# Graph layer: edge aggregation, linear attention and routed expert mixture

A Trainium2 kernel in raw Bass, and a series of changes to it. Each change is traced through the code, then its result is given.

The kernel runs in stages: `normalize` builds a half-precision table and the edge lists, `aggregate` sums gathered rows per node tile and computes attention, `fold` prepares weights, and `mix` and `experts` route each node through expert layers. In `aggregate`, 441 edge entries run in 7 chunks of 63, interleaved with 7 node tiles per chunk. For each entry GpSimd gathers rows into a ring, VectorE builds a selection matrix in `picks`, TensorE multiplies the two into PSUM (`ag`) and the matrix by ones into `dg`, and VectorE adds the results to `K.acc` and `K.deg`. Within a stage engines are ordered by explicit semaphores, whose counts in `aggregate` are computed from the entry, tile or chunk number, and each stage's `Memory.clear` frees its semaphores and ends in an all-engine barrier.

## The inputs

The reference program's inputs, by name, type and shape:

~~~text
x: float32 [6250, 512]
src: int32 [100000]
dst: int32 [100000]
L0_gnn_W_self: float32 [512, 512]
L0_gnn_W_neigh: float32 [512, 512]
L0_gnn_bias: float32 [512]
L0_gnn_gamma: float32 [512]
L0_gnn_beta: float32 [512]
L0_mix_norm_gamma: float32 [512]
L0_mix_w_qkv: float32 [1536, 512]
L0_mix_w_out: float32 [512, 512]
L0_mix_out_gamma: float32 [512]
L0_ffn_Wg: float32 [512, 8]
L0_ffn_bg: float32 [8]
L0_ffn_W1: float32 [8, 512, 256]
L0_ffn_b1: float32 [8, 256]
L0_ffn_W2: float32 [8, 256, 512]
L0_ffn_b2: float32 [8, 512]
~~~

## The kernel

This version passes the check below. Parts that the changes do not touch are left out, as marked.

~~~python
from contextlib import ExitStack
import numpy as np
import concourse.bass as bass
import concourse.mybir as mybir
F32, F16, I32 = mybir.dt.float32, mybir.dt.float16, mybir.dt.int32
ALU = mybir.AluOpType
ACT = mybir.ActivationFunctionType
AX = mybir.AxisListType
MAX_ALL = bass.bass_isa.ReduceOp.max
P = 128
N_NODES, DIM = 6250, 512
N_EDGES = 100000
HEADS, HEAD_DIM = 8, 64
PAIRS = HEADS // 2
EXPERTS, HIDDEN = 8, 256
EPS = 1e-5
TILES = -(-N_NODES // P)
ROWS = TILES * P
CHUNK = 7
CHUNKS = TILES // CHUNK
KC = DIM // P
GROUP = 2
GROUPS = -(-N_EDGES // (GROUP * P)) + 1
G_PART = 98
G_BLOCKS = GROUPS // G_PART
ENTRIES = 441
EDGE_COLS = GROUP * (GROUPS + 1)
PER_CHUNK = ENTRIES // CHUNKS
PER_STEP = 8
RING = 3
XS = 2048.0
BIG = 1e30
X1W = 528
BUCKET = ROWS
XT = ROWS // P + EXPERTS - 1
UNROLL = 8
ROUNDS = 44
assert CHUNKS * CHUNK == TILES and G_PART * G_BLOCKS == GROUPS and PER_CHUNK * CHUNKS == ENTRIES
assert GROUPS + TILES - 1 <= ENTRIES
class Names:
    pass
class Memory:
    def __init__(self, nc, ctx, stage):
        self.nc, self.ctx, self.stage, self.named = nc, ctx, stage, []
        ctx.callback(self.clear)
    def clear(self):
        if self.named:
            self.nc.clear_and_free_semaphores(self.named)
            self.nc.all_engine_barrier()
    def sb(self, name, shape, dtype=F32):
        return self.ctx.enter_context(self.nc.sbuf_tensor(f"{self.stage}_{name}", shape, dtype))
    def ps(self, name, shape, dtype=F32):
        return self.ctx.enter_context(self.nc.psum_tensor(f"{self.stage}_{name}", shape, dtype))
    def sem(self, name):
        self.named.append(self.nc.alloc_semaphore(name=f"{self.stage}_{name}"))
        return self.named[-1]
    def sems(self, name, n):
        return [self.sem(f"{name}{i}") for i in range(n)]
def flat(ap):
    return ap.rearrange("p a b -> p (a b)")
def bcast(ap, n):
    return ap.unsqueeze(2).to_broadcast([ap.shape[0], ap.shape[1], n])
def wait_past(eng, sem, count):
    if not (isinstance(count, int) and count <= 0):
        eng.wait_ge(sem, count)
def chunks(eng, body):
    body(0)
    with eng.Fori(1, CHUNKS) as c:
        body(c)
def in_turn(eng, total, unroll, lag, body):
    for t in range(unroll):
        body(t, t)
    with eng.Fori(1, total // unroll) as c:
        for i in range(unroll):
            body(unroll * c + i, i)
    for t in range(total, total + lag):
        body(t, t % unroll)
def stage(total, t, lag):
    at = t - lag
    return at if not isinstance(t, int) or 0 <= at < total else None
def count_before(t, i):
    return t if i == 0 else t - 1
class Chain:
    def __init__(self, eng, sem, n, t):
        self.eng, self.sem, self.n, self.t, self.k = eng, sem, n, t, 0
    def __call__(self, ins):
        self.k += 1
        assert self.k <= self.n
        ins.then_inc(self.sem, 1)
        self.eng.wait_ge(self.sem, self.n * self.t + self.k)
def power_of_two(dve, link, out, biggest, one_over, tmp_i):
    link(dve.tensor_scalar(out, biggest, 1e-30, None, ALU.max))
    link(dve.tensor_scalar(tmp_i, out.bitcast(I32), 0x7F800000, None, ALU.bitwise_and))
    link(dve.tensor_scalar(one_over, tmp_i.bitcast(F32), 2.0 ** -14, None, ALU.mult))
    link(dve.reciprocal(out, one_over))
def entry_groups(dve, link, K, begun, holds):
    for b in range(G_BLOCKS):
        link(dve.tensor_scalar(begun[:, :], K.pos[0:G_PART, 0:ENTRIES], K.gstart[:, b:b + 1], None, ALU.is_ge))
        ins = dve.scalar_tensor_tensor(out=holds[:, b, :], in0=K.pos[0:G_PART, 0:ENTRIES], scalar=K.gend[:, b:b + 1],
                                       in1=begun[:, :], op0=ALU.is_lt, op1=ALU.mult)
        if b < G_BLOCKS - 1:
            link(ins)
    return ins
def entry_sums(pe, K, psum_e, holds):
    for r in range(3):
        for b in range(G_BLOCKS):
            mm = pe.matmul(psum_e[r][:, 0:ENTRIES], K.lhs[:, r, b:b + 1], holds[:, b, :],
                           start=(b == 0), stop=(b == G_BLOCKS - 1))
    return mm
def entry_values(dve, link, K, psum_e, wrow):
    link(dve.tensor_scalar(K.ent[:, 0, 0:ENTRIES], psum_e[0][:, 0:ENTRIES], float(GROUPS), float(GROUP), ALU.add, ALU.mult))
    link(dve.tensor_tensor(wrow[:, :], psum_e[2][:, 0:ENTRIES], K.pos[0:1, 0:ENTRIES], ALU.mult))
    link(dve.tensor_tensor(K.ent[:, 1, 0:ENTRIES], psum_e[1][:, 0:ENTRIES], wrow[:, :], ALU.add))
def normalize(nc, K, D):
    with ExitStack() as ctx:
# ... lines 116 to 127 left out
        sd_all = m.sb("sd_all", [P, TILES])
        staged = 3 * KC
        wq = flat(K.acc[:, 0:staged, :]).rearrange("p (a b) -> p a b", a=KC)
        gam = m.sb("gam", [P, KC])
        wmax = m.sb("wmax", [P, 1])
        wall = m.sb("wall", [P, 1])
        wscale = m.sb("wscale", [P, 1])
        wbits = m.sb("wbits", [P, 1], I32)
        unscale = m.sb("unscale", [P, 1])
        dst_i = m.sb("dst_i", [P, EDGE_COLS], I32)
        dst_g = m.sb("dst_g", [G_PART, G_BLOCKS, GROUP * P], I32)
        gwin = m.sb("gwin", [G_PART, 2, G_BLOCKS], I32)
        gcount = m.sb("gcount", [G_PART, G_BLOCKS])
        glast = m.sb("glast", [G_PART, G_BLOCKS])
        before = m.sb("before", [G_PART, G_BLOCKS])
        begun = m.sb("begun", [G_PART, ENTRIES])
        holds = m.sb("holds", [G_PART, G_BLOCKS, ENTRIES])
        wrow = m.sb("wrow", [1, ENTRIES])
        oob = m.sb("oob", [P, (EXPERTS * BUCKET + P) // P], I32)
# ... lines 147 to 155 left out
        cnt_ok, prefix_ok, holds_ok, ent_ok = m.sem("cnt_ok"), m.sem("prefix_ok"), m.sem("holds_ok"), m.sem("ent_ok")
        var2_ok, sd2_ok = m.sem("var2_ok"), m.sem("sd2_ok")
        block = ctx.enter_context(nc.Block())
        @block.sync
        def _(sp):
            for i in range(CHUNK):
                sp.dma_start(x[:, i, :], D["x"][i * P:(i + 1) * P, :]).then_inc(x_in[i], 16)
            sp.dma_start(dst_g[:, :, :], D["dst_groups"]).then_inc(e_in, 16)
            sp.dma_start(dst_i[:, :], D["dst"]).then_inc(e_in, 16)
            sp.dma_start(K.src[:, :], D["src"]).then_inc(e_in, 16)
            sp.dma_start(wq[:, :, :], D["wqkv"]).then_inc(w_in, 16)
            sp.dma_start(gam[:, :], D["norm_gamma"]).then_inc(w_in, 16)
            def store(c, i):
                sp.wait_ge(lo_ok, CHUNK * c + i + 1)
                sp.dma_start(D["table"][bass.ds((CHUNK * c + i) * P, P), :],
                             flat(halves[:, i, :, :])).then_inc(stored[i], 16)
            with sp.Fori(0, CHUNKS - 1) as c:
                for i in range(CHUNK):
                    sp.wait_ge(x_free, CHUNK * c + i + 1)
# ... lines 175 to 184 left out
        def _(pool):
# ... lines 186 to 203 left out
            pool.iota(K.node[:, :], [[0, 1]], base=0, channel_multiplier=1,
                      allow_small_or_imprecise_dtypes=True).then_inc(made, 1)
            pool.memset(K.deg[:, :], 0.0).then_inc(made, 1)
            pool.memset(K.kmax[:, :], -BIG).then_inc(made, 1)
            pool.memset(K.m_old[:, :], -BIG).then_inc(made, 1)
# ... lines 209 to 211 left out
            for t in range(staged, TILES):
                pool.memset(K.acc[:, t, :], 0.0).then_inc(made, 1)
            pool.wait_ge(split_ok, 1)
            for t in range(staged):
                pool.memset(K.acc[:, t, :], 0.0).then_inc(made, 1)
        @block.scalar
        def _(act):
            def tiles(c):
                act.wait_ge(veps_ok, c + 1)
                act.activation(sd[:, :], veps[:, :], ACT.Sqrt).then_inc(sd_ok, 1)
                act.wait_ge(scale_ok, c + 1)
                for i in range(CHUNK):
# ... lines 224 to 226 left out
                    act.wait_ge(x_free, CHUNK * c + i + 1)
                    act.copy(halves[:, i, 0, :], xn[:, i, :]).then_inc(hi_ok, 1)
            chunks(act, tiles)
            act.wait_ge(var2_ok, 1)
# ... lines 231 to 242 left out
        def _(dve):
            done = [0]
            def link(ins):
                done[0] += 1
                ins.then_inc(link_ok, 1)
                dve.wait_ge(link_ok, done[0])
            def edge_tables():
                dve.wait_ge(e_in, 48)
                dve.wait_ge(made, 11)
                link(dve.tensor_copy(K.dst[:, :], dst_i[:, :]))
                link(dve.memset(K.ent[:, :, :], 0))
                link(dve.tensor_reduce(gwin[:, 0, :], dst_g[:, :, :], AX.X, ALU.min))
                link(dve.tensor_reduce(gwin[:, 1, :], dst_g[:, :, :], AX.X, ALU.max))
                link(dve.tensor_scalar(gwin[:, :, :], gwin[:, :, :], 7, None, ALU.arith_shift_right))
                link(dve.tensor_copy(K.gfirst[:, :], gwin[:, 0, :]))
                link(dve.tensor_copy(glast[:, :], gwin[:, 1, :]))
                link(dve.tensor_tensor(gcount[:, :], glast[:, :], K.gfirst[:, :], ALU.subtract))
                dve.tensor_scalar(gcount[:, :], gcount[:, :], 1.0, None, ALU.add).then_inc(cnt_ok, 1)
                dve.wait_ge(prefix_ok, 1)
                link(dve.memset(before[:, 0:1], 0.0))
# ... lines 263 to 280 left out
            def weights_max():
                dve.wait_ge(w_in, 32)
                for k in range(KC):
                    link(dve.tensor_scalar(wq[:, k, :], wq[:, k, :], gam[:, k:k + 1], None, ALU.mult))
                dve.tensor_reduce(wmax[:, :], flat(wq[:, :, :]), AX.X, ALU.max,
                                  apply_absolute_value=True).then_inc(wmax_ok, 1)
            def weights_split():
                dve.wait_ge(wall_ok, 1)
                power_of_two(dve, link, wscale[:, :], wall[:, :], unscale[:, :], wbits[:, :])
                link(dve.tensor_scalar(flat(K.wq_hi[:, :, :]), flat(wq[:, :, :]), wscale[:, :], None, ALU.mult))
                dve.scalar_tensor_tensor(out=flat(K.wq_lo[:, :, :]), in0=flat(wq[:, :, :]), scalar=wscale[:, :],
                                         in1=flat(K.wq_hi[:, :, :]), op0=ALU.mult, op1=ALU.subtract).then_inc(split_ok, 1)
            def tiles(c):
                for i in range(CHUNK):
# ... lines 295 to 313 left out
                for i in range(CHUNK):
                    dve.wait_ge(hi_ok, CHUNK * c + i + 1)
                    dve.tensor_tensor(halves[:, i, 1, :], xn[:, i, :], halves[:, i, 0, :],
                                      ALU.subtract).then_inc(lo_ok, 1)
            weights_max()
            chunks(dve, tiles)
# ... lines 320 to 331 left out
def aggregate(nc, K, D):
    with ExitStack() as ctx:
# ... lines 334 to 341 left out
        q_top = m.sb("q_top", [P, HEADS])
        q_sum = m.sb("q_sum", [P, HEADS])
        kbuf = m.sb("kbuf", [P, CHUNK, DIM])
        vbuf = m.sb("vbuf", [P, CHUNK, PAIRS, P + 1])
        rq, pad_bias = m.sb("rq", [P, CHUNK]), m.sb("pad_bias", [P, CHUNK])
        rq_ok = m.sem("rq_ok")
        m_new = m.sb("m_new", [P, PAIRS])
        m_step = m.sb("m_step", [P, PAIRS])
        decay = m.sb("decay", [P, PAIRS])
        diag = m.sb("diag", [P, PAIRS, P])
        ag = [m.ps(f"ag{i}", [P, DIM]) for i in range(2)]
        dg = m.ps("dg", [P, 512])
        bank_a, bank_b = m.ps("bank_a", [P, DIM]), m.ps("bank_b", [P, DIM])
        tp = m.ps("tp", [P, 2 * KC, P], F16)
        ct = [m.ps(f"ct{i}", [P, 2, P + 1]) for i in range(2)]
        gathered, col_ok, picks_ok, ag_ok, acc_ok = (m.sem(s) for s in (
            "gathered_x", "col_ok", "picks_ok", "ag_ok", "acc_ok"))
        g_in = K.g_in
        spare = m.sem("spare")
        xr_in, tp_ok, xt_ok = m.sem("xr_in"), m.sem("tp_ok"), m.sem("xt_ok")
        q_ok, k_ok, v_ok = m.sem("q_ok"), m.sem("k_ok"), m.sem("v_ok")
        q_sub, q_exp_ok, q_chain, q_done, q_st = (m.sem(s) for s in ("q_sub", "q_exp_ok", "q_chain", "q_done", "q_st"))
        k_in, v_in, kmax_ok = m.sem("k_in"), m.sem("v_in"), m.sem("kmax_ok")
        ones_ok, kt_ok, m_chain, diag_ok, mb_ok = (m.sem(s) for s in ("ones_ok", "kt_ok", "m_chain", "diag_ok", "mb_ok"))
        decay_ok, k_less, k_exp, ct_ok, ct_done = (m.sem(s) for s in ("decay_ok", "k_less", "k_exp", "ct_ok", "ct_done"))
        block = ctx.enter_context(nc.Block())
        @block.sync
        def _(sp):
            def chunk(c):
                for i in range(CHUNK):
                    t = CHUNK * c + i
                    wait_past(sp, tp_ok, t)
                    sp.dma_start(flat(xrow[:, :, :]), D["table"][bass.ds(t * P, P), :]).then_inc(xr_in, 16)
                    if i > 0:
                        sp.wait_ge(q_done, t)
                        sp.dma_start(D["q"][bass.ds((t - 1) * P, P), :], flat(q[:, :, :])).then_inc(q_st, 16)
                sp.wait_ge(q_done, CHUNK * c + CHUNK)
                sp.dma_start(D["q"][bass.ds((CHUNK * c + CHUNK - 1) * P, P), :], flat(q[:, :, :])).then_inc(q_st, 16)
            chunks(sp, chunk)
            sp.wait_ge(q_st, 16 * TILES)
        @block.gpsimd
        def _(pool):
            pool.memset(vbuf[:, :, :, P:P + 1], 1.0).then_inc(ones_ok, 1)
            def chunk(c):
                for e in range(PER_CHUNK):
                    n, slot = PER_CHUNK * c + e, e % RING
                    group = pool.value_load(K.ent[0:1, 0, bass.ds(n, 1)], min_val=0, max_val=EDGE_COLS - GROUP)
                    wait_past(pool, ag_ok, n - RING + 1)
                    pool.tensor_copy(cols[:, slot, :], K.src[:, bass.ds(group, GROUP)]).then_inc(col_ok, 1)
                    pool.wait_ge(col_ok, n + 1)
                    pool.sem_inc(spare, 1)
                    for u in range(GROUP):
                        pool.indirect_dma_start(rows[:, slot, u, :], None, D["table"],
                                                bass.IndirectOffsetOnAxis(ap=cols[:, slot, u:u + 1], axis=0)
                                                ).then_inc(g_in[slot], 16)
            chunks(pool, chunk)
        @block.tensor
        def _(pe):
            def entry(c, e):
                n, slot = PER_CHUNK * c + e, e % RING
                pe.wait_ge(g_in[slot], 16 * GROUP * (PER_CHUNK // RING * c + e // RING + 1))
                pe.wait_ge(picks_ok, n + 1)
                wait_past(pe, acc_ok, n if e == 0 else n - 1)
                for u in range(GROUP):
                    for h in range(2):
                        pe.matmul(ag[e % 2][:, :], picks[:, slot, u, :], rows[:, slot, u, h * DIM:(h + 1) * DIM],
                                  start=(u == 0 and h == 0), stop=(u == GROUP - 1 and h == 1))
                for u in range(GROUP):
                    mm = pe.matmul(dg[:, e % 2:e % 2 + 1], picks[:, slot, u, :], K.ones16[:, :],
                                   start=(u == 0), stop=(u == GROUP - 1))
                mm.then_inc(ag_ok, 1)
            def project(bank, part):
                w = slice(part * DIM, (part + 1) * DIM)
                todo = [(a, b, k) for k in range(KC) for a, b in ((0, K.wq_hi), (0, K.wq_lo), (KC, K.wq_hi))]
                for j, (a, b, k) in enumerate(todo):
                    mm = pe.matmul(bank[:, :], x_t[:, a + k, :], b[:, k, w], start=(j == 0), stop=(j == len(todo) - 1))
                return mm
            def chunk(c):
                for i in range(CHUNK):
                    t, e0 = CHUNK * c + i, PER_STEP * i
                    pe.wait_ge(xr_in, 16 * (t + 1))
                    wait_past(pe, xt_ok, t)
                    for k in range(2 * KC):
                        mm = pe.transpose(tp[:, k, :], xrow[:, k, :], K.ident16[:, :])
                    mm.then_inc(tp_ok, 1)
                    entry(c, e0)
                    entry(c, e0 + 1)
                    pe.wait_ge(xt_ok, t + 1)
                    if i > 0:
                        pe.wait_ge(v_in, t)
                    else:
                        wait_past(pe, v_in, t)
                        wait_past(pe, m_chain, c * 3)
                    project(bank_a, 0).then_inc(q_ok, 1)
                    entry(c, e0 + 2)
                    entry(c, e0 + 3)
                    wait_past(pe, k_in, t)
                    if i == 0:
                        wait_past(pe, k_less, CHUNK * c)
                    project(bank_b, 1).then_inc(k_ok, 1)
                    entry(c, e0 + 4)
                    entry(c, e0 + 5)
                    pe.wait_ge(q_sub, t + 1)
                    project(bank_a, 2).then_inc(v_ok, 1)
                    entry(c, e0 + 6)
                    entry(c, e0 + 7)
                e1 = PER_STEP * CHUNK
                pe.wait_ge(kmax_ok, CHUNK * (c + 1))
                pe.wait_ge(v_in, CHUNK * (c + 1))
                for p in range(PAIRS):
                    mm = pe.transpose(bank_a[:, p * P:(p + 1) * P], K.kmax[:, p * P:(p + 1) * P], K.ident[:, :])
                mm.then_inc(kt_ok, 1)
                entry(c, e1)
                entry(c, e1 + 1)
                pe.wait_ge(diag_ok, c + 1)
                for p in range(PAIRS):
                    mm = pe.matmul(bank_b[:, p * P:(p + 1) * P], K.ones[:, :], diag[:, p, :], start=True, stop=True)
                mm.then_inc(mb_ok, 1)
                entry(c, e1 + 2)
                entry(c, e1 + 3)
                wait_past(pe, ct_done, c)
                for i in range(CHUNK):
                    pe.wait_ge(k_exp, CHUNK * c + i + 1)
                    for p in range(PAIRS):
                        mm = pe.matmul(ct[p // 2][:, p % 2, :], kbuf[:, i, p * P:(p + 1) * P], vbuf[:, i, p, :],
                                       start=(i == 0 and p % 2 == 0), stop=(i == CHUNK - 1), skip_group_check=True)
                    if i < 3:
                        entry(c, e1 + 4 + i)
                mm.then_inc(ct_ok, 1)
# ... lines 471 to 473 left out
        def _(act):
            def chunk(c):
                act.copy(rq[:, :], K.rq[:, bass.ds(CHUNK * c, CHUNK)]).then_inc(rq_ok, 1)
                act.copy(pad_bias[:, :], K.pad_bias[:, bass.ds(CHUNK * c, CHUNK)]).then_inc(rq_ok, 1)
                act.wait_ge(rq_ok, 2 * c + 2)
                for i in range(CHUNK):
                    t = CHUNK * c + i
                    act.wait_ge(tp_ok, t + 1)
                    wait_past(act, v_ok, t)
                    act.copy(x_t[:, :, :], tp[:, :, :]).then_inc(xt_ok, 1)
                    act.wait_ge(q_sub, t + 1)
                    act.activation(q_exp[:, :, :], q_exp[:, :, :], ACT.Exp, scale=rq[:, i:i + 1]).then_inc(q_exp_ok, 1)
                    act.wait_ge(k_ok, t + 1)
                    if i == 0:
                        wait_past(act, ct_ok, c)
                    act.activation(kbuf[:, i, :], bank_b[:, :], ACT.Identity, bias=pad_bias[:, i:i + 1],
                                   scale=rq[:, i:i + 1]).then_inc(k_in, 1)
                    act.wait_ge(v_ok, t + 1)
                    act.activation(vbuf[:, i, :, 0:P], bank_a[:, :].rearrange("p (a b) -> p a b", a=PAIRS), ACT.Copy,
                                   scale=rq[:, i:i + 1]).then_inc(v_in, 1)
                act.wait_ge(m_chain, 3 * c + 2)
                act.activation(decay[:, :], m_step[:, :], ACT.Exp).then_inc(decay_ok, 1)
                for i in range(CHUNK):
                    act.wait_ge(k_less, CHUNK * c + i + 1)
                    act.activation(kbuf[:, i, :], kbuf[:, i, :], ACT.Exp).then_inc(k_exp, 1)
            chunks(act, chunk)
        @block.vector
        def _(dve):
            def pick(c, e):
                n, slot = PER_CHUNK * c + e, e % RING
                col = dve.value_load(K.ent[0:1, 0, bass.ds(n, 1)], min_val=0, max_val=EDGE_COLS - GROUP)
                win = dve.value_load(K.ent[0:1, 1, bass.ds(n, 1)], min_val=0, max_val=TILES - 1)
                wait_past(dve, ag_ok, n - RING + 1)
                for u in range(GROUP):
                    ins = dve.tensor_scalar(picks[:, slot, u, :], K.iota16[:, :], K.dst[:, bass.ds(col + u, 1)],
                                            K.base[:, bass.ds(win, 1)], ALU.subtract, ALU.is_equal)
                ins.then_inc(picks_ok, 1)
            def take(c, e):
                n = PER_CHUNK * c + e
                win = dve.value_load(K.ent[0:1, 1, bass.ds(n, 1)], min_val=0, max_val=TILES - 1)
                wait_past(dve, acc_ok, n)
                dve.wait_ge(ag_ok, n + 1)
                acc = flat(K.acc[:, bass.ds(win, 1), :])
                dve.tensor_tensor(acc, acc, ag[e % 2][:, :], ALU.add)
                deg = K.deg[:, bass.ds(win, 1)]
                dve.tensor_tensor(deg, deg, dg[:, e % 2:e % 2 + 1], ALU.add).then_inc(acc_ok, 1)
                pick(c, e + 1) if e < PER_CHUNK - 1 else pick(c + 1, 0)
            def chunk(c):
                for i in range(CHUNK):
                    t, e0 = CHUNK * c + i, PER_STEP * i
                    for e in range(3):
                        take(c, e0 + e)
                    dve.wait_ge(q_ok, t + 1)
                    q_ps = bank_a[:, :].rearrange("p (a b) -> p a b", a=HEADS)
                    dve.tensor_reduce(q_top[:, :], q_ps, AX.X, ALU.max).then_inc(q_chain, 1)
                    dve.wait_ge(q_chain, 3 * t + 1)
                    dve.tensor_tensor(q_exp[:, :, :], q_ps, bcast(q_top[:, :], HEAD_DIM), ALU.subtract).then_inc(q_sub, 1)
                    take(c, e0 + 3)
                    take(c, e0 + 4)
                    dve.wait_ge(q_exp_ok, t + 1)
                    dve.tensor_reduce(q_sum[:, :], q_exp[:, :, :], AX.X, ALU.add).then_inc(q_chain, 1)
                    dve.wait_ge(q_chain, 3 * t + 2)
                    dve.reciprocal(q_sum[:, :], q_sum[:, :]).then_inc(q_chain, 1)
                    dve.wait_ge(q_chain, 3 * t + 3)
                    wait_past(dve, q_st, 16 * t)
                    dve.tensor_tensor(q[:, :, :], q_exp[:, :, :], bcast(q_sum[:, :], HEAD_DIM), ALU.mult).then_inc(q_done, 1)
                    take(c, e0 + 5)
                    dve.wait_ge(k_in, t + 1)
                    wait_past(dve, kmax_ok, t)
                    dve.tensor_tensor(K.kmax[:, :], K.kmax[:, :], kbuf[:, i, :], ALU.max).then_inc(kmax_ok, 1)
                    take(c, e0 + 6)
                    take(c, e0 + 7)
                e1 = PER_STEP * CHUNK
                dve.wait_ge(kt_ok, c + 1)
                dve.tensor_reduce(m_new[:, :], bank_a[:, :].rearrange("p (a b) -> p a b", a=PAIRS), AX.X,
                                  ALU.max).then_inc(m_chain, 1)
                dve.wait_ge(m_chain, 3 * c + 1)
                dve.tensor_tensor(m_step[:, :], K.m_old[:, :], m_new[:, :], ALU.subtract).then_inc(m_chain, 1)
                dve.wait_ge(m_chain, 3 * c + 2)
                dve.tensor_copy(K.m_old[:, :], m_new[:, :]).then_inc(m_chain, 1)
                for p in range(PAIRS):
                    ins = dve.tensor_scalar(diag[:, p, :], K.ident[:, :], m_new[:, p:p + 1], None, ALU.mult)
                ins.then_inc(diag_ok, 1)
                for e in range(3):
                    take(c, e1 + e)
                dve.wait_ge(mb_ok, c + 1)
                for i in range(CHUNK):
                    dve.tensor_tensor(kbuf[:, i, :], kbuf[:, i, :], bank_b[:, :], ALU.subtract).then_inc(k_less, 1)
                    if i < 4:
                        take(c, e1 + 3 + i)
                dve.wait_ge(decay_ok, c + 1)
                dve.wait_ge(ct_ok, c + 1)
                for p in range(PAIRS):
                    ins = dve.scalar_tensor_tensor(out=K.context[:, p, :], in0=K.context[:, p, :],
                                                   scalar=decay[:, p:p + 1], in1=ct[p // 2][:, p % 2, :],
                                                   op0=ALU.mult, op1=ALU.add)
                ins.then_inc(ct_done, 1)
            pick(0, 0)
            chunks(dve, chunk)
def next_round(nc, K, D):
    with ExitStack() as ctx:
        m = Memory(nc, ctx, "list")
        begun, holds = m.sb("begun", [G_PART, ENTRIES]), m.sb("holds", [G_PART, G_BLOCKS, ENTRIES])
        wrow = m.sb("wrow", [1, ENTRIES])
        psum_e = [m.ps(f"psum_e{i}", [1, 512]) for i in range(3)]
        link_ok, holds_ok, ent_ok = m.sem("link_ok"), m.sem("holds_ok"), m.sem("ent_ok")
        block = ctx.enter_context(nc.Block())
        @block.tensor
        def _(pe):
            pe.wait_ge(holds_ok, 1)
            entry_sums(pe, K, psum_e, holds).then_inc(ent_ok, 1)
        @block.vector
        def _(dve):
            done = [0]
            def link(ins):
                done[0] += 1
                ins.then_inc(link_ok, 1)
                dve.wait_ge(link_ok, done[0])
            link(dve.tensor_scalar(K.gstart[:, :], K.gstart[:, :], -float(ENTRIES), None, ALU.add))
            link(dve.tensor_scalar(K.gend[:, :], K.gend[:, :], -float(ENTRIES), None, ALU.add))
# ... lines 594 to 597 left out
    with ExitStack() as ctx:
# ... lines 599 to 606 left out
        def _(pool):
            def entry(n):
                group = pool.value_load(K.ent[0:1, 0, bass.ds(n, 1)], min_val=0, max_val=EDGE_COLS - GROUP)
                wait_past(pool, ag_ok, n)
                pool.tensor_copy(cols[:, :], K.src[:, bass.ds(group, GROUP)]).then_inc(col_ok, 1)
                pool.wait_ge(col_ok, n + 1)
                pool.sem_inc(spare, 1)
# ... lines 614 to 653 left out
def fold(nc, K, D):
    with ExitStack() as ctx:
# ... lines 656 to 680 left out
        def _(pool):
            pool.wait_ge(wmax_ok, 1)
            pool.partition_all_reduce(wall[:, :], wmax[:, :], P, MAX_ALL).then_inc(wall_ok, 1)
# ... lines 684 to 695 left out
        def _(act):
            act.wait_ge(tp_ok, 1)
            act.copy(heads_t[:, :, :], tp[:, :, :]).then_inc(heads_t_ok, 1)
            act.wait_ge(c2_ok, 1)
            for p in range(PAIRS):
                act.copy(K.c2[:, p, :], c2[p][:, :]).then_inc(c2_in, 1)
        @block.vector
        def _(dve):
            done = [0]
            def link(ins):
                done[0] += 1
                ins.then_inc(link_ok, 1)
                dve.wait_ge(link_ok, done[0])
# ... lines 709 to 719 left out
            link(dve.tensor_scalar(K.falling[:, :], K.pos[:, 0:EXPERTS], -1.0, float(EXPERTS), ALU.mult, ALU.add))
            dve.wait_ge(w_in, 32)
            dve.tensor_reduce(wmax[:, :], w32[:, :, :, :].rearrange("p a b c -> p (a b c)"), AX.X, ALU.max,
                              apply_absolute_value=True).then_inc(wmax_ok, 1)
# ... lines 724 to 730 left out
def mix(nc, K, D):
    with ExitStack() as ctx:
# ... lines 733 to 743 left out
        y, y_t = m.sb("y", [P, CHUNK, KC, P]), m.sb("y_t", [P, KC, P])
        logit, top, hot = m.sb("logit", [P, EXPERTS]), m.sb("top", [P, 1]), m.sb("hot", [P, EXPERTS])
        place, slot_f = m.sb("place", [P, EXPERTS]), m.sb("slot_f", [P, 1])
        slots, ids = m.sb("slots", [P, 1], I32), m.sb("ids", [P, 1], I32)
        tpx, tpm = m.ps("tpx", [P, 2 * KC, P], F16), m.ps("tpm", [P, 2 * KC, P], F16)
        tpq, tpy = m.ps("tpq", [P, KC, P]), m.ps("tpy", [P, KC, P])
        g, o = m.ps("g", [P, DIM]), m.ps("o", [P, DIM])
        small = m.ps("small", [P, 512])
        lg, rank, total = small[:, 0:8], small[:, 8:16], small[:, 16:24]
        S = Names()
        S.ids_st = K.ids_st
        (S.xr_in, S.q_in, S.xres_in, S.tpx_ok, S.tpq_ok, S.tpm_ok, S.x_t_ok, S.q_t_ok, S.m_t_ok, S.mean_ok,
         S.hi_ok, S.lo_ok, S.g_ok, S.o_ok, S.h_ok, S.var_ok, S.sd_ok, S.norm_ok, S.hn_ok, S.on_ok, S.sum_ok,
         S.x1_ok, S.var1_ok, S.sd1_ok, S.norm1_ok, S.y_ok, S.tpy_ok, S.y_t_ok, S.lg_ok, S.hot_ok, S.rank_ok,
         S.slot_ok, S.chain_a, S.chain_b, S.chain_c, S.chain_d, S.x1_st, S.spare, S.ids_ok) = (
            m.sem(name) for name in (
             "xr_in q_in xres_in tpx_ok tpq_ok tpm_ok x_t_ok q_t_ok m_t_ok mean_ok hi_ok lo_ok g_ok o_ok h_ok "
             "var_ok sd_ok norm_ok hn_ok on_ok sum_ok x1_ok var1_ok sd1_ok norm1_ok y_ok tpy_ok y_t_ok lg_ok "
             "hot_ok rank_ok slot_ok chain_a chain_b chain_c chain_d x1_st spare ids_ok").split())
        LAG_GO, LAG_TAIL = 1, 3
        block = ctx.enter_context(nc.Block())
        @block.sync
        def _(sp):
            def load(t):
                wait_past(sp, S.tpx_ok, t)
                sp.dma_start(flat(xrow[:, :, :]), D["table"][bass.ds(t * P, P), :]).then_inc(S.xr_in, 16)
                wait_past(sp, S.tpq_ok, t)
                sp.dma_start(flat(qrow[:, :, :]), D["q"][bass.ds(t * P, P), :]).then_inc(S.q_in, 16)
            def body(t, i):
                if (a := stage(TILES, t, 0)) is not None:
                    load(a)
                if (a := stage(TILES, t, LAG_GO)) is not None:
                    wait_past(sp, S.sum_ok, a)
                    sp.dma_start(xres[:, :], D["x"][bass.ds(a * P, P), :]).then_inc(S.xres_in, 16)
                if (a := stage(TILES, t, LAG_TAIL)) is not None:
                    sp.wait_ge(S.hot_ok, a + 1)
                    sp.dma_start(D["x1"][bass.ds(a * P, P), :], x1[:, (i - LAG_TAIL) % CHUNK, :]).then_inc(S.x1_st, 16)
            in_turn(sp, TILES, CHUNK, LAG_TAIL, body)
            sp.wait_ge(S.x1_st, 16 * TILES)
        @block.gpsimd
        def _(pool):
            def body(t, i):
                if (a := stage(TILES, t, LAG_GO)) is not None:
                    pool.wait_ge(S.xres_in, 16 * (a + 1))
                    pool.tensor_tensor(xres[:, :], xres[:, :], K.vec[:, 2, :], ALU.add).then_inc(S.chain_c, 1)
                    pool.wait_ge(S.hn_ok, a + 1)
                    wait_past(pool, S.x1_ok, a)
                    pool.tensor_tensor(hg[:, :], hn[:, :], K.vec[:, 1, :], ALU.mult).then_inc(S.chain_c, 1)
                    pool.wait_ge(S.chain_c, 2 * a + 2)
                    pool.tensor_tensor(hg[:, :], hg[:, :], xres[:, :], ALU.add).then_inc(S.sum_ok, 1)
                if (a := stage(TILES, t, LAG_TAIL)) is not None:
                    pool.wait_ge(S.slot_ok, a + 1)
                    pool.sem_inc(S.spare, 1)
                    pool.indirect_dma_start(D["perm"], bass.IndirectOffsetOnAxis(ap=slots[:, :], axis=0),
                                            ids[:, :], None).then_inc(S.ids_st, 16)
            in_turn(pool, TILES, CHUNK, LAG_TAIL, body)
            pool.wait_ge(S.ids_st, 16 * TILES)
        @block.tensor
        def _(pe):
# ... lines 803 to 887 left out
        def _(dve):
# ... lines 889 to 891 left out
            def body(t, i):
# ... lines 893 to 916 left out
                if go is not None:
# ... lines 918 to 943 left out
                    dve.tensor_scalar(x1[:, n, DIM:DIM + 1], mv1[:, 1:2], EPS, None, ALU.add).then_inc(S.var1_ok, 1)
                    dve.wait_ge(S.sd1_ok, go + 1)
                    link(dve.reciprocal(x1[:, n, DIM:DIM + 1], sd1[:, :]))
                    dve.scalar_tensor_tensor(out=x1[:, n, DIM + 1:DIM + 2], in0=mv1[:, 0:1], scalar=-1.0,
                                             in1=x1[:, n, DIM:DIM + 1], op0=ALU.mult, op1=ALU.mult).then_inc(S.norm1_ok, 1)
                if tail is not None:
                    link = Chain(dve, S.chain_d, 4, tail)
                    dve.wait_ge(S.rank_ok, tail + 1)
                    wait_past(dve, S.ids_st, 16 * tail)
                    link(dve.tensor_tensor(place[:, :], K.run[:, :], rank, ALU.add))
                    link(dve.tensor_tensor(place[:, :], place[:, :], hot[:, :], ALU.mult))
# ... lines 955 to 957 left out
                    link(dve.tensor_scalar(K.node[:, :], K.node[:, :], float(P), None, ALU.add))
                    dve.tensor_tensor(K.run[:, :], K.run[:, :], total, ALU.add).then_inc(S.slot_ok, 1)
                    dve.wait_ge(S.slot_ok, tail + 1)
            in_turn(dve, TILES, CHUNK, LAG_TAIL, body)
def experts(nc, K, D):
    U = UNROLL
    LAG_Y, LAG_TY, LAG_H, LAG_TH, LAG_F = range(5)
    with ExitStack() as ctx:
# ... lines 966 to 975 left out
        h, h_t, f = m.sb("h", [P, 2, HIDDEN]), m.sb("h_t", [P, 2, 2, P]), m.sb("f", [P, DIM])
        ex, score = m.sb("ex", [P, EXPERTS]), m.sb("score", [P, U])
        tpy = [m.ps(f"tpy{i}", [P, KC, P]) for i in range(2)]
        hp = [m.ps(f"hp{i}", [P, HIDDEN]) for i in range(2)]
        tph = [m.ps(f"tph{i}", [P, 2, P]) for i in range(2)]
        fp = [m.ps(f"fp{i}", [P, DIM]) for i in range(2)]
        S = Names()
        (S.w_in, S.b_in, S.link_ok, S.lots_ok, S.cleared, S.y_ok, S.sum_ok, S.score_ok, S.tpy_ok, S.y_t_ok,
         S.hp_ok, S.h_ok, S.tph_ok, S.h_t_ok, S.fp_ok, S.f_ok, S.out_ok, S.spare, S.gone) = (
            m.sem(name) for name in (
             "w_in b_in link_ok lots_ok cleared y_ok sum_ok score_ok tpy_ok y_t_ok hp_ok h_ok tph_ok h_t_ok "
             "fp_ok f_ok out_ok spare gone").split())
        idx_in, rows_in, out_st = m.sems("idx_in", U), K.rows_in, K.out_st
        block = ctx.enter_context(nc.Block())
        def turns(t, i):
            return t // U + 1 if isinstance(t, int) else (t - i) // U + 1
        @block.sync
        def _(sp):
            sp.dma_start(w1[:, :, :, :], D["w1"]).then_inc(S.w_in, 16)
            sp.dma_start(w2[:, :, :, :], D["w2"]).then_inc(S.w_in, 16)
            sp.dma_start(b1[:, :, :], D["b1"]).then_inc(S.b_in, 16)
            sp.dma_start(flat(b2[:, :, :]), D["b2"].to_broadcast([P, EXPERTS * DIM])).then_inc(S.b_in, 16)
            sp.wait_ge(S.lots_ok, 1)
            def round_(c):
                for i in range(U):
                    t = U * c + i
                    at = sp.value_load(lots[0:1, 1, bass.ds(t, 1)], min_val=0, max_val=EXPERTS * BUCKET)
                    wait_past(sp, out_st[i], 16 * c)
                    sp.sem_inc(S.gone, 1)
                    sp.dma_start(idx[:, i:i + 1], D["perm"][bass.ds(at, P), :]).then_inc(idx_in[i], 16)
# ... lines 1006 to 1009 left out
        def _(pool):
            pool.memset(rows[:, :, :], 0.0).then_inc(S.cleared, 1)
            pool.wait_ge(S.cleared, 1)
            def round_(c):
                for i in range(U):
# ... lines 1015 to 1023 left out
            def scatter(t, j):
                pool.wait_ge(S.out_ok, t + 1)
                pool.sem_inc(S.spare, 1)
                pool.indirect_dma_start(D["out"], bass.IndirectOffsetOnAxis(ap=idx[:, j:j + 1], axis=0), out[:, j, :],
                                        None, bounds_check=ROWS - 1, oob_is_err=False).then_inc(out_st[j], 16)
# ... lines 1029 to 1096 left out
        def _(dve):
            done = [0]
            def link(ins):
                done[0] += 1
                ins.then_inc(S.link_ok, 1)
                dve.wait_ge(S.link_ok, done[0])
# ... lines 1103 to 1114 left out
            def all_tiles(v):
                return v.unsqueeze(1).to_broadcast([1, XT, EXPERTS])
# ... lines 1117 to 1132 left out
            def body(t, i):
# ... lines 1134 to 1145 left out
                if (a := stage(XT, t, LAG_F)) is not None:
# ... lines 1147 to 1149 left out
                    wait_past(dve, S.out_ok, a)
                    dve.tensor_tensor(f[:, :], fp[b][:, :], flat(b2[:, bass.ds(e, 1), :]), ALU.add).then_inc(S.f_ok, 1)
                    dve.wait_ge(S.f_ok, a + 1)
                    if not (isinstance(a, int) and a < U):
# ... lines 1154 to 1157 left out
def program(nc, D):
    with ExitStack() as ctx:
        m = Memory(nc, ctx, "all")
        K = Names()
# ... lines 1162 to 1177 left out
        K.context = m.sb("context", [P, PAIRS, P + 1])
        K.m_old = m.sb("m_old", [P, PAIRS])
        K.run = m.sb("run", [P, EXPERTS])
        K.node = m.sb("node", [P, 1])
        K.scratch = m.sb("scratch", [P, 64])
        acc_held = ctx.enter_context(ExitStack())
        K.acc = Memory(nc, acc_held, "held").sb("acc", [P, TILES, DIM])
        with ExitStack() as early:
            m2 = Memory(nc, early, "early")
            K.src, K.dst = m2.sb("src_cols", [P, EDGE_COLS], I32), m2.sb("dst_cols", [P, EDGE_COLS])
            K.ent = m2.sb("ent", [1, 2, ENTRIES + 7], I32)
            K.rounds = m2.sb("rounds", [1, 1], I32)
            K.gfirst, K.gstart, K.gend = (m2.sb(n, [G_PART, G_BLOCKS]) for n in ("gfirst", "gstart", "gend"))
            K.lhs = m2.sb("lhs", [G_PART, 3, G_BLOCKS])
            K.kmax = m2.sb("kmax", [P, DIM])
            K.wq_hi, K.wq_lo = m2.sb("wq_hi", [P, KC, 3 * DIM], F16), m2.sb("wq_lo", [P, KC, 3 * DIM], F16)
            normalize(nc, K, D)
            aggregate(nc, K, D)
            further = nc.values_load(K.rounds[0:1, 0:1], min_val=0, max_val=ROUNDS)
            with nc.If(further > 0):
                with nc.Fori(0, further):
                    next_round(nc, K, D)
            nc.all_engine_barrier()
        with ExitStack() as late:
            m2 = Memory(nc, late, "late")
            K.wn_hi, K.wn_lo = m2.sb("wn_hi", [P, 2, KC, DIM], F16), m2.sb("wn_lo", [P, 2, KC, DIM], F16)
            K.c2, K.vec = m2.sb("c2", [P, PAIRS, DIM]), m2.sb("vec", [P, 4, DIM])
            K.wg, K.bg, K.falling = m2.sb("wg", [P, KC, EXPERTS]), m2.sb("bg", [P, EXPERTS]), m2.sb("falling", [P, EXPERTS])
            K.unscale = m2.sb("unscale", [P, 1])
            fold(nc, K, D)
            mix(nc, K, D)
        acc_held.close()
        experts(nc, K, D)
def lay_out(a):
    def rows(w):
        return np.ascontiguousarray(w.reshape(-1, P, w.shape[-1]).transpose(1, 0, 2))
# ... lines 1214 to 1242 left out
def kernel(**inputs):
# ... lines 1244 to 1247 left out
    D = {k: nc.dram_tensor(f"in_{k}", v.shape, mybir.dt.from_np(v.dtype), kind="ExternalInput").ap()
         for k, v in arrays.items()}
    for k, s, d in (("table", (ROWS, 2 * DIM), F16), ("q", (ROWS, DIM), F32), ("perm", (EXPERTS * BUCKET + P, 1), I32),
                    ("x1", (ROWS, X1W), F32)):
        D[k] = nc.dram_tensor(f"dram_{k}", s, d, kind="Internal").ap()
    D["out"] = nc.dram_tensor("out", (ROWS, DIM), F32, kind="ExternalOutput").ap()
# ... lines 1254 to 1257 left out
~~~

## The check

Each version is built for the chip and then run in the instruction-level simulator with its race detector on. The run must end, and the outputs must be finite and agree with the reference within bounds. A version can fail by a data race (a PSUM bank conflict among them), a semaphore race, a deadlock, NaN or inf, wrong values, a read of memory that it has not written, or a refusal by the build. The simulator fills memory that was never written with NaN and refuses most reads of bytes that still belong to an earlier tile.

## Change 1, to the kernel above

~~~diff
--- before.py
+++ after.py
@@ -2,7 +2,7 @@
 import numpy as np
 import concourse.bass as bass
 import concourse.mybir as mybir
-F32, F16, I32 = mybir.dt.float32, mybir.dt.float16, mybir.dt.int32
+F32, F16, I32, I16 = mybir.dt.float32, mybir.dt.float16, mybir.dt.int32, mybir.dt.int16
 ALU = mybir.AluOpType
 ACT = mybir.ActivationFunctionType
 AX = mybir.AxisListType
@@ -27,7 +27,8 @@
 EDGE_COLS = GROUP * (GROUPS + 1)
 PER_CHUNK = ENTRIES // CHUNKS
 PER_STEP = 8
-RING = 3
+RING = 7
+AHEAD = 3
 XS = 2048.0
 BIG = 1e30
 X1W = 528
@@ -134,7 +135,7 @@
         wscale = m.sb("wscale", [P, 1])
         wbits = m.sb("wbits", [P, 1], I32)
         unscale = m.sb("unscale", [P, 1])
-        dst_i = m.sb("dst_i", [P, EDGE_COLS], I32)
+        src_i, dst_i = m.sb("src_i", [P, EDGE_COLS], I32), m.sb("dst_i", [P, EDGE_COLS], I32)
         dst_g = m.sb("dst_g", [G_PART, G_BLOCKS, GROUP * P], I32)
         gwin = m.sb("gwin", [G_PART, 2, G_BLOCKS], I32)
         gcount = m.sb("gcount", [G_PART, G_BLOCKS])
@@ -162,7 +163,7 @@
                 sp.dma_start(x[:, i, :], D["x"][i * P:(i + 1) * P, :]).then_inc(x_in[i], 16)
             sp.dma_start(dst_g[:, :, :], D["dst_groups"]).then_inc(e_in, 16)
             sp.dma_start(dst_i[:, :], D["dst"]).then_inc(e_in, 16)
-            sp.dma_start(K.src[:, :], D["src"]).then_inc(e_in, 16)
+            sp.dma_start(src_i[:, :], D["src"]).then_inc(e_in, 16)
             sp.dma_start(wq[:, :, :], D["wqkv"]).then_inc(w_in, 16)
             sp.dma_start(gam[:, :], D["norm_gamma"]).then_inc(w_in, 16)
             def store(c, i):
@@ -250,6 +251,7 @@
                 dve.wait_ge(e_in, 48)
                 dve.wait_ge(made, 11)
                 link(dve.tensor_copy(K.dst[:, :], dst_i[:, :]))
+                link(dve.tensor_copy(K.src[:, :], src_i[:, :]))
                 link(dve.memset(K.ent[:, :, :], 0))
                 link(dve.tensor_reduce(gwin[:, 0, :], dst_g[:, :, :], AX.X, ALU.min))
                 link(dve.tensor_reduce(gwin[:, 1, :], dst_g[:, :, :], AX.X, ALU.max))
@@ -348,14 +350,14 @@
         m_new = m.sb("m_new", [P, PAIRS])
         m_step = m.sb("m_step", [P, PAIRS])
         decay = m.sb("decay", [P, PAIRS])
-        diag = m.sb("diag", [P, PAIRS, P])
+        diag = flat(q_exp[:, :, :]).rearrange("p (a b) -> p a b", a=PAIRS)
         ag = [m.ps(f"ag{i}", [P, DIM]) for i in range(2)]
         dg = m.ps("dg", [P, 512])
         bank_a, bank_b = m.ps("bank_a", [P, DIM]), m.ps("bank_b", [P, DIM])
         tp = m.ps("tp", [P, 2 * KC, P], F16)
         ct = [m.ps(f"ct{i}", [P, 2, P + 1]) for i in range(2)]
-        gathered, col_ok, picks_ok, ag_ok, acc_ok = (m.sem(s) for s in (
-            "gathered_x", "col_ok", "picks_ok", "ag_ok", "acc_ok"))
+        col_ok, picks_ok, ag_ok, acc_ok, deg_ok = (m.sem(s) for s in (
+            "col_ok", "picks_ok", "ag_ok", "acc_ok", "deg_ok"))
         g_in = K.g_in
         spare = m.sem("spare")
         xr_in, tp_ok, xt_ok = m.sem("xr_in"), m.sem("tp_ok"), m.sem("xt_ok")
@@ -406,6 +408,7 @@
                     for h in range(2):
                         pe.matmul(ag[e % 2][:, :], picks[:, slot, u, :], rows[:, slot, u, h * DIM:(h + 1) * DIM],
                                   start=(u == 0 and h == 0), stop=(u == GROUP - 1 and h == 1))
+                wait_past(pe, deg_ok, n)
                 for u in range(GROUP):
                     mm = pe.matmul(dg[:, e % 2:e % 2 + 1], picks[:, slot, u, :], K.ones16[:, :],
                                    start=(u == 0), stop=(u == GROUP - 1))
@@ -513,11 +516,14 @@
                 win = dve.value_load(K.ent[0:1, 1, bass.ds(n, 1)], min_val=0, max_val=TILES - 1)
                 wait_past(dve, acc_ok, n)
                 dve.wait_ge(ag_ok, n + 1)
+                deg = K.deg[:, bass.ds(win, 1)]
+                dve.tensor_tensor(deg, deg, dg[:, e % 2:e % 2 + 1], ALU.add).then_inc(deg_ok, 1)
                 acc = flat(K.acc[:, bass.ds(win, 1), :])
-                dve.tensor_tensor(acc, acc, ag[e % 2][:, :], ALU.add)
-                deg = K.deg[:, bass.ds(win, 1)]
-                dve.tensor_tensor(deg, deg, dg[:, e % 2:e % 2 + 1], ALU.add).then_inc(acc_ok, 1)
-                pick(c, e + 1) if e < PER_CHUNK - 1 else pick(c + 1, 0)
+                dve.tensor_tensor(acc, acc, ag[e % 2][:, :], ALU.add).then_inc(acc_ok, 1)
+                if e + AHEAD < PER_CHUNK:
+                    pick(c, e + AHEAD)
+                else:
+                    pick(c + 1, e + AHEAD - PER_CHUNK)
             def chunk(c):
                 for i in range(CHUNK):
                     t, e0 = CHUNK * c + i, PER_STEP * i
@@ -568,7 +574,8 @@
                                                    scalar=decay[:, p:p + 1], in1=ct[p // 2][:, p % 2, :],
                                                    op0=ALU.mult, op1=ALU.add)
                 ins.then_inc(ct_done, 1)
-            pick(0, 0)
+            for e in range(AHEAD):
+                pick(0, e)
             chunks(dve, chunk)
 def next_round(nc, K, D):
     with ExitStack() as ctx:
@@ -1184,7 +1191,7 @@
         K.acc = Memory(nc, acc_held, "held").sb("acc", [P, TILES, DIM])
         with ExitStack() as early:
             m2 = Memory(nc, early, "early")
-            K.src, K.dst = m2.sb("src_cols", [P, EDGE_COLS], I32), m2.sb("dst_cols", [P, EDGE_COLS])
+            K.src, K.dst = m2.sb("src_cols", [P, EDGE_COLS], I16), m2.sb("dst_cols", [P, EDGE_COLS])
             K.ent = m2.sb("ent", [1, 2, ENTRIES + 7], I32)
             K.rounds = m2.sb("rounds", [1, 1], I32)
             K.gfirst, K.gstart, K.gend = (m2.sb(n, [G_PART, G_BLOCKS]) for n in ("gfirst", "gstart", "gend"))
~~~

The change deepens the gather ring to seven, issues picks three entries ahead, stores `K.src` as 16-bit integers, lays `diag` over `q_exp` and adds `deg_ok`. Two things are to be checked: whether `acc_ok` and `deg_ok` order every reuse of `ag` and `dg`, and whether every access of `q_exp` is ordered against the `diag` accesses that share its bytes.

Each `ag` tensor is one 2048-byte bank, chosen by `e % 2`; `dg` is a single bank. Entry n waits for `acc_ok` at n - 1, or at n when e is 0, since entries 62 and 0 both use `ag[0]`. `acc_ok` now sits on the `ag` add, so the bank's previous contents have been read. Picks run three ahead, so `picks_ok` says nothing about `take` of n - 1; `wait_past(pe, deg_ok, n)` requires all n earlier `dg` reads. Ring slots repeat after 7 entries, 63 is 9 × 7, and slot writers wait for `ag_ok` at n - 6.

`q_exp` and `diag` both hold 512 floats per partition. After its last `q_exp` read VectorE issues the `K.kmax` update, then waits for `kt_ok`, which TensorE raises only after that update's `kmax_ok`. The Trainium skill's PSUM page calls VectorE's queue strict FIFO, so the read precedes the `diag` writes. TensorE's `diag` reads raise `mb_ok`, which VectorE awaits before the next chunk's `q_exp` write; ACT follows through `q_sub`.

Verdict: it passes the check.

Result: the version passed the check.

## Change 2, on top of change 1

~~~diff
--- before.py
+++ after.py
@@ -251,7 +251,6 @@
                 dve.wait_ge(e_in, 48)
                 dve.wait_ge(made, 11)
                 link(dve.tensor_copy(K.dst[:, :], dst_i[:, :]))
-                link(dve.tensor_copy(K.src[:, :], src_i[:, :]))
                 link(dve.memset(K.ent[:, :, :], 0))
                 link(dve.tensor_reduce(gwin[:, 0, :], dst_g[:, :, :], AX.X, ALU.min))
                 link(dve.tensor_reduce(gwin[:, 1, :], dst_g[:, :, :], AX.X, ALU.max))
@@ -557,6 +556,7 @@
                 dve.tensor_tensor(m_step[:, :], K.m_old[:, :], m_new[:, :], ALU.subtract).then_inc(m_chain, 1)
                 dve.wait_ge(m_chain, 3 * c + 2)
                 dve.tensor_copy(K.m_old[:, :], m_new[:, :]).then_inc(m_chain, 1)
+                dve.wait_ge(q_done, CHUNK * (c + 1))
                 for p in range(PAIRS):
                     ins = dve.tensor_scalar(diag[:, p, :], K.ident[:, :], m_new[:, p:p + 1], None, ALU.mult)
                 ins.then_inc(diag_ok, 1)
~~~

The change removes the copy from `src_i` into `K.src` in `edge_tables` and adds a wait on `q_done` before the `diag` writes. Two things are to be checked: whether `K.src` holds the source indices before `aggregate` copies them into `cols`, and whether the `q_done` wait orders the last read of `q_exp` before `diag` overwrites it.

The source indices enter SBUF through `sp.dma_start(src_i[:, :], D["src"])`, whose 16 counts are part of the `e_in` total of 48. In the version it starts from, `link(dve.tensor_copy(K.src[:, :], src_i[:, :]))` carries them on into the 16-bit `K.src`, and this diff deletes that line. The indices now stop in `src_i`, a buffer of `normalize`, while `K.src` stays as it was allocated in the `early` scope.

In `aggregate`, GpSimd's entry 0 reaches `pool.tensor_copy(cols[:, slot, :], K.src[:, bass.ds(group, GROUP)])` at once, since `wait_past` skips a count of 0 - 7 + 1. That copy reads `K.src` bytes never written. On a chip the gather would then use whatever those bytes held as row numbers.

At the second place, `q_done` rises once per tile, 7 times per chunk, on VectorE ahead of the wait for `CHUNK * (c + 1)`. That orders the last `q_exp` read before the `diag` writes, so this place holds. The program already breaks at the first `K.src` read.

Verdict: it reads memory that it has not written, or goes out of bounds.

Result: the version read memory that it had not written, or went out of bounds.

~~~text
RuntimeError: Attempt to read data for sbuf tensor early_src_cols (id: 24) accessed memory that's uninitialized
~~~

## Change 3, on top of change 1

~~~diff
--- before.py
+++ after.py
@@ -557,6 +557,7 @@
                 dve.tensor_tensor(m_step[:, :], K.m_old[:, :], m_new[:, :], ALU.subtract).then_inc(m_chain, 1)
                 dve.wait_ge(m_chain, 3 * c + 2)
                 dve.tensor_copy(K.m_old[:, :], m_new[:, :]).then_inc(m_chain, 1)
+                dve.wait_ge(q_done, CHUNK * (c + 1))
                 for p in range(PAIRS):
                     ins = dve.tensor_scalar(diag[:, p, :], K.ident[:, :], m_new[:, p:p + 1], None, ALU.mult)
                 ins.then_inc(diag_ok, 1)
~~~

The change adds a vector-engine wait for `q_done` to reach `CHUNK * (c + 1)` just before the `diag` writes in `aggregate`. Two things are to be checked: whether the increments issued before that wait suffice to reach its count in every chunk, and whether the accesses of `q_exp` and `diag`, which share bytes, are ordered in both directions across chunks.

The `q` multiply carries `.then_inc(q_done, 1)` and runs once for each of the 7 tiles of a chunk. At the new wait in chunk c VectorE has therefore issued 7 × (c + 1) increments, exactly `CHUNK * (c + 1)`: 7 in chunk 0 and 49 in chunk 6. The last multiply waits for `q_st` at 16 × (7c + 6), which are the stores of tiles up to 7c + 5; SP issues the last of those once `q_done` reaches 7c + 6. Nothing in that chain needs chunk c's `diag` writes, so the wait is always met.

ACT's exponential of `q_exp` raises `q_exp_ok`, which VectorE awaits before its sum and its multiply. That multiply is the chunk's last `q_exp` read, and `q_done` now shows its completion before `diag` overwrites the bytes. In the other direction TensorE reads `diag` after `diag_ok` and raises `mb_ok`. VectorE passes `dve.wait_ge(mb_ok, c + 1)` within the same chunk, ahead of the next chunk's `q_exp` subtraction, and ACT touches `q_exp` only after that subtraction's `q_sub`.

Verdict: it passes the check.

Result: the version passed the check.

## Change 4, on top of change 3

~~~diff
--- before.py
+++ after.py
@@ -408,7 +408,6 @@
                     for h in range(2):
                         pe.matmul(ag[e % 2][:, :], picks[:, slot, u, :], rows[:, slot, u, h * DIM:(h + 1) * DIM],
                                   start=(u == 0 and h == 0), stop=(u == GROUP - 1 and h == 1))
-                wait_past(pe, deg_ok, n)
                 for u in range(GROUP):
                     mm = pe.matmul(dg[:, e % 2:e % 2 + 1], picks[:, slot, u, :], K.ones16[:, :],
                                    start=(u == 0), stop=(u == GROUP - 1))
~~~

The change removes the tensor engine's wait on `deg_ok` before the `dg` matmuls in `entry`. Two things are to be checked: whether the remaining `acc_ok` wait ensures that `take` has read a `dg` column before a later entry rewrites it, and whether a matmul into one `dg` column leaves intact the other column that `take` may still be reading.

Entry n writes column `e % 2` of `dg`, last used within a chunk by entry n - 2. Its wait for `acc_ok` at n - 1 covers `take` of n - 2, whose `deg` add stands ahead of the `acc_ok` add on VectorE's strict FIFO queue. At e = 0 the wait is for n, because entry 62 also used column 0. The column's own contents are therefore read before they are rewritten.

`dg` is 512 floats per partition, 2048 bytes, so both columns lie in one bank. The loop `for e in range(AHEAD):` issues three picks up front. Entry 1 thus needs `picks_ok` at 2, which the second pick meets, and `acc_ok` at 0, which `wait_past` skips. Once entry 0 raises `ag_ok`, VectorE's `take` reads `dg` column 0 while TensorE may run entry 1's matmul into column 1.

A matmul with `start` clears bits and no data, so column 0 keeps its value. Yet the Trainium skill's PSUM page says that two engines on one bank and quadrant collide even at disjoint columns, and the read can return wrong data. Nothing orders this pair.

Verdict: it fails with a data race.

Result: the version failed with a data race.

~~~text
PsumBankConflict: PSUM bank conflict (core 0): PE WRITE(aggregate_dg) and the earlier DVE READ(aggregate_dg) both use PSUM bank 2, partitions 0-31, and nothing orders them: the earlier instruction is DVE instruction #250 and engine PE is only synchronized with DVE instructions through #247. Two engines may not access one 2048-byte PSUM bank within the same 32-partition quadrant at the same time, reads included and whether or not their bytes overlap (here partitions 0-127 on DVE and 0-127 on PE): the bank is one single-ported RAM per partition and the hardware does not arbitrate. On trn2 the NEFF runs to completion and NRT reports TRAINIUM_NC_ERROR_TYPE_PSUM_COLLISION (NRT_EXEC_COMPLETED_WITH_ERR, code 1004), a colliding read can return corrupted data and a colliding Activation or DVE write is mostly dropped; measured for every pairing of a PE write, an Activation read or write and a DVE read or write in one block, clean across quadrants and across banks. Order the two with a semaphore wait, or put them on different banks. (neuron-cc's scheduler fences such pairs, in a pass concourse does not run; Tile serializes the accesses to each PSUM bank.)
[cut]
~~~
